# A change to a kernel

A Trainium2 kernel in raw Bass. Each change is traced through the code before it is run; then its result is given, and at the end why.

## The inputs

From the reference program:

~~~python
kernel_name = 'mk_flamingo_gated_d1_seqx_r4_c8bf11'
~~~

The reference program's inputs, by name, type and shape:

~~~text
x: float32 [4, 512, 512]
itok_BxS_13_99985: int32 [4, 512]
ctx_2048: float32 [4, 512, 512]
g_xattn: float32 [1]
g_ffn: float32 [1]
L0_ffn_ln1_w: float32 [512]
L0_ffn_ln2_w: float32 [512]
L0_ffn_Wq: float32 [512, 512]
L0_ffn_Wk: float32 [512, 512]
L0_ffn_Wv: float32 [512, 512]
L0_ffn_Wo: float32 [512, 512]
L0_ffn_A: float32 [512, 16]
L0_ffn_B: float32 [16, 2048]
L0_ffn_W_in_base: float32 [2048, 512]
L0_ffn_W_up_base: float32 [2048, 512]
L0_ffn_W_down: float32 [512, 2048]
~~~

## The kernel

This version passes the check below. Parts that the changes do not touch are left out, as marked.

~~~python
from contextlib import ExitStack
import concourse.bass as bass
from concourse import mybir
F32 = mybir.dt.float32
F32R = mybir.dt.float32r
I32 = mybir.dt.int32
ALU = mybir.AluOpType
ACT = mybir.ActivationFunctionType
AXX = mybir.AxisListType.X
P = 128
NB, S, D = 4, 512, 512
T = NB * S
DT = D // P
TT = S // P
NT = T // P
E = 4
PER_EXPERT = 25000 // E
ITEMS = T // P + E - 1
EW = DT * D
H, HD, R = 16, 32, 16
QH = P // HD
NQ = H // QH
F = 2048
NCH = F // P
CW = 2 * DT * P
LN_EPS, RMS_EPS = 1e-5, 1e-6
MASKED = -1e30
SCALE = float(HD) ** -0.5
MOD_SCALE = 0.1
HI, LO = 0, 1
Q_LO, Q_HI, K_HI, K_LO = range(4)
GATE, UP, YS, QKB, ATT = (0, 6), (3, 7), (1, 2, 4, 5), 3, 7
SCORE = {3: (0, 0, 0), 2: (1, 0, 512), 0: (1, 384, 896), 1: (2, 0, 1024)}
# ... lines 34 to 46 stand in the diff
NS = len(RING)
GROUPS = ((0,), (1, 2), (3, 4), (5, 6), (7, 8, 9), (10, 11, 12, 13), (14, 15, 16, 17, 18))
GROUP_OF = {i: g for g, items in enumerate(GROUPS) for i in items}
IC = 20
FIRST_ITEMS = TT + E - 1
# ... lines 52 to 59 stand in the diff
    with ctx:
        def sb(name, shape, dt=F32):
            return ctx.enter_context(nc.sbuf_tensor(name, shape, dt))
        def sem(name):
# ... lines 64 to 73 left out
        prob = [flat[:, 4096 + PACKED * k:4096 + PACKED * (k + 1)] for k in range(2)]
        vp = flat[:, 6656:6656 + TT * H * R].rearrange("p (t h r) -> p t h r", t=TT, h=H)
# ... lines 76 to 90 left out
        braw = stream[0:R, 0, 0:F]
        hT = sb("hT", [P, 2, DT, S], F32R)
        hTf = hT[:, :, :, :].rearrange("p a d t -> p (a d t)")
        inv_rhs = hTf[:, 0:NT * IC].rearrange("p (t i) -> p t i", t=NT)
        inv_lhs = hTf[:, 1024:1024 + NT * P].rearrange("p (t c) -> p t c", t=NT)
        wqs = sb("wqs", [P, 2, 2, DT, P], F32R)
        stack = sb("stack", [3 * HD, 2, 2, S], F32R)
        vw = sb("vw", [P, 2, DT, H * R], F32R)
# ... lines 99 to 107 stand in the diff
        ones = sb("ones", [P, P])
        xi = sb("xi", [P, D])
        tri = xi[:, 0:P]
        sil = sb("sil", [P, S])
        act_sb = sb("act_sb", [P, S])
        ysb = sb("ysb", [P, D])
        araw = sb("araw", [P, DT, R])
# ... lines 115 to 152 left out
        bchunk = sb("bchunk", [96, 2, P], F32R)
        asc = sb("asc", [P, DT, R])
        itab = sb("itab", [1, IC], I32)
        st = sb("st", [P, 8 * 6])
# ... lines 157 to 163 stand in the diff
        rc = ysb[:, 320:448].rearrange("p (m e t) -> p m e t", m=2, e=E)
        jf = ysb[:, 448:512].rearrange("p (e t) -> p e t", e=E)
        reach = sil[:, 0:256].rearrange("p (b e t) -> p b e t", b=TT, e=E)
        cnt = sil[:, 256:384].rearrange("p (m c) -> p m c", m=2)
        cum, exc = sil[:, 384:448], sil[:, 448:512]
        haT, att_low, att_sum, zrow = xi[0:R, :], ysb[0:R, :], act_sb[0:R, :], sil[0:R, :]
        bank = [ctx.enter_context(nc.psum_tensor(f"bank{k}", [P, 512], F32)) for k in range(8)]
# ... lines 171 to 174 left out
        const_ok, iota_ok, bd_zero = sem("const_ok"), sem("iota_ok"), sem("bd_zero")
        pool_own, dve_own, act_own = sem("pool_own"), sem("dve_own"), sem("act_own")
        onehot_ok, ranks_ok, index_ok, items_ok = sem("onehot_ok"), sem("ranks_ok"), sem("index_ok"), sem("items_ok")
        rows_ok, place_ok, inv_ok, issued = (sem(n) for n in ("rows_ok", "place_ok", "inv_ok", "issued"))
        zeros_ok, bst_zero = sem("zeros_ok"), sem("bst_zero")
# ... lines 180 to 187 left out
        y_done, y_copied, y_stored = sem("y_done"), sem("y_copied"), sem("y_stored")
        x1_in, y_in, res_out, res_in = sem("x1_in"), sem("y_in"), sem("res_out"), sem("res_in")
        ln_ok, hb_ok, fin_ok = sem("ln_ok"), sem("hb_ok"), sem("fin_ok")
        hb_turned, ht_hi, ht_lo = sem("hb_turned"), sem("ht_hi"), sem("ht_lo")
        vp_done, vpa_ok, vpb_ok = sem("vp_done"), sem("vpa_ok"), sem("vpb_ok")
        ha_done, ha_low, ha_ok = sem("ha_done"), sem("ha_low"), sem("ha_ok")
        wq_hi, wq_lo = sem("wq_hi"), sem("wq_lo")
        qk_done, qk_hi, qk_lo = sem("qk_done"), sem("qk_hi"), sem("qk_lo")
        stk = [sem(f"stk{k}") for k in range(2)]
        vst_hi, vst_lo = sem("vst_hi"), sem("vst_lo")
        s_done, nb_ok, exp_ok = sem("s_done"), sem("nb_ok"), sem("exp_ok")
        pn_ok, pn_act, pn_pool = sem("pn_ok"), sem("pn_act"), sem("pn_pool")
        p_turned, pt_hi, pt_lo, pv_done = sem("p_turned"), sem("pt_hi"), sem("pt_lo"), sem("pv_done")
# ... lines 201 to 203 left out
        cg_hi, cg_lo, cd_hi, cd_lo = (sem(n) for n in ("cg_hi", "cg_lo", "cd_hi", "cd_lo"))
# ... lines 205 to 208 left out
        def prob_rows(par, qt):
            at = SCORE[qt][2]
            return prob[par][:, at:at + P * (qt + 1)]
        def gu_view(cols):
            return cols.rearrange("p (m d f) -> p m d f", m=2, d=DT)
        def loads_of(b, c):
            half = c // 2
# ... lines 216 to 228 left out
        def _(sp):
# ... lines 230 to 249 left out
            def load_y(b):
                rows = y_tiles[bass.ds(b, 1)]
# ... lines 252 to 260 left out
            def load_stack(b, q, j):
                g = b * NQ + q
                if j == 0:
                    sp.wait_ge(qk_lo, g * 2 + 2)
                    if q:
                        sp.wait_ge(s_done, g * (3 * QH) - 3)
                elif q == 0 and j == 1:
                    pass
                else:
                    sp.wait_ge(s_done, g * (3 * QH) + (j - 1) * 3)
                rows = slice(HD * j, HD * j + HD)
                for k, (a, c) in enumerate(((Q_HI, K_HI), (Q_LO, K_HI), (Q_HI, K_LO))):
                    sp.dma_start(stack[HD * k:HD * k + HD, j % 2, :, :].bitcast(F32),
                                 qk[rows, q % 2, a:c + 1:c - a, :].bitcast(F32)).then_inc(stk[j % 2], 16)
            def load_x(b):
                rows = x_tiles[bass.ds(b, 1)]
                sp.wait_ge(p_turned, b * (H * 3))
                sp.dma_start(x1, rows).then_inc(x1_in, 16)
            def store_residual(b):
                rows = res_tiles[bass.ds(b, 1)]
                sp.wait_ge(ln_own, (b + 1) * K_LN)
                sp.dma_start(rows, x1).then_inc(res_out, 16)
            def load_residual(b, first=False):
                rows = res_tiles[bass.ds(b, 1)]
                if not first:
                    sp.wait_ge(out_in, b * 16)
                sp.dma_start(xt, rows).then_inc(res_in, 16)
            def load_next(b):
                for par in range(2):
                    cols = wmlp[:, par:par + 1, :]
                    sp.wait_ge(cg_lo, b * NCH + NCH - 1 + par)
                    sp.dma_start(stream[:, par, 0:CW], cols[:, :, 0:CW]).then_inc(cg_in[par], 16)
                    sp.wait_ge(cd_lo, b * NCH + NCH - 1 + par)
                    sp.dma_start(stream[:, par, CW:CW + D], cols[:, :, CW:CW + D]).then_inc(cd_in[par], 16)
            def store_before(b):
                rows = out_tiles[bass.ds(b - 1, 1)]
                sp.wait_ge(fin_out, b + 1)
                sp.dma_start(rows, xt).then_inc(out_in, 16)
            def batch(b, more, first=False):
                for j in range(2):
                    load_stack(b, 0, j)
                if not first:
                    store_before(b)
                for j in range(2, QH):
                    load_stack(b, 0, j)
                if not first:
                    load_residual(b)
                for q in range(1, NQ):
                    for j in range(QH):
                        load_stack(b, q, j)
                if more:
                    load_y(b + 1)
                    load_x(b + 1)
                with sp.Fori(1, NCH // 2) as c2:
                    for par in range(2):
                        load_chunk(b, c2 * 2 + par, par)
                if more:
                    store_residual(b + 1)
                if more:
                    load_next(b)
                else:
                    for tt in range(TT):
                        sp.wait_ge(fin_out, b + 2 + tt)
                        sp.dma_start(out_tiles[b, :, tt, :], xt[:, tt, :]).then_inc(out_in, 16)
            sp.wait_ge(vw_mm, DT)
            sp.wait_ge(y_stored, 16 * FIRST_ITEMS)
# ... lines 327 to 331 left out
            sp.wait_ge(res_out, 16)
            sp.wait_ge(xn_ok, 16)
            load_residual(0, first=True)
            sp.wait_ge(y_stored, 16 * ITEMS)
            for b in range(NB):
                batch(b, b < NB - 1, first=b == 0)
            sp.wait_ge(out_in, (NB - 1 + TT) * 16)
        @block.gpsimd
        def _(pool):
            g = nc.gpsimd
            g.memset(ident[:, :], 0.0).then_inc(pool_own, 1)
            g.memset(ones[:, :], 1.0).then_inc(pool_own, 1)
            pool.wait_ge(pool_own, 2)
            g.affine_select(out=tri[:, :], in_=ones[:, :], compare_op=ALU.is_gt, fill=0.0,
                            base=0, pattern=[[1, P]], channel_multiplier=-1).then_inc(const_ok, 1)
            g.affine_select(out=ident[:, :], in_=ident[:, :], compare_op=ALU.not_equal, fill=1.0,
                            base=0, pattern=[[-1, P]], channel_multiplier=1).then_inc(const_ok, 1)
            g.iota(iot[:, 0:P], [[1, P]], base=P, channel_multiplier=0).then_inc(pool_own, 1)
            g.iota(iot[:, P:P + IC], [[1, IC]], base=0, channel_multiplier=0).then_inc(pool_own, 1)
            g.iota(iot[:, P + IC:P + IC + NT], [[P, NT]], base=P - T, channel_multiplier=1).then_inc(pool_own, 1)
            g.iota(iot[:, P + IC + NT:P + IC + NT + 1], [[0, 1]], base=T, channel_multiplier=1).then_inc(pool_own, 1)
            g.iota(iot[:, P + IC + NT + 1:], [[1, E]], base=1 - E, channel_multiplier=0).then_inc(pool_own, 1)
# ... lines 354 to 369 stand in the diff
            def weights_low(b, q, which):
                pool.wait_ge(wq_hi, (b * NQ + q) * 2 + which + 1)
                g.tensor_tensor(wqs[:, LO, which, :, :], wqk_v[:, which, :, q * P:q * P + P],
                                wqs[:, HI, which, :, :].bitcast(F32), ALU.subtract).then_inc(wq_lo, 1)
            def gather(i):
                if i >= NS:
                    pool.wait_ge(xn_ok, i - NS + 1)
                elif RING[i] < 8:
# ... lines 378 to 380 left out
            def scatter(i):
                pool.wait_ge(y_copied, i + 1)
                g.indirect_dma_start(ys, bass.IndirectOffsetOnAxis(ap=sidx[:, i:i + 1], axis=0),
                                     ysb[:, :], None).then_inc(y_stored, 16)
# ... lines 385 to 394 left out
            g.memset(apad[:, :, :].bitcast(F32), 0.0).then_inc(pool_own, 1)
            pool.wait_ge(a_in, 16)
            pool.wait_ge(small_in, 32)
            for dt in range(DT):
                ins = g.tensor_scalar(asc[:, dt, :], araw[:, dt, :], lns[:, 1, dt:dt + 1], None, ALU.mult)
# ... lines 400 to 408 stand in the diff
                turn(i)
            pool.wait_ge(wqk_in, 16)
            for dt in range(DT):
                turn(5 + dt)
# ... lines 413 to 415 left out
            for i in range(5 + DT, ITEMS):
# ... lines 417 to 420 left out
            def normalise(n):
                pool.wait_ge(rr_ok, n + 1)
                for qt in NORM_POOL:
                    rows = prob_rows(n % 2, qt)
                    g.tensor_scalar(rows, rows, rr[:, n % 2, qt:qt + 1], None, ALU.mult).then_inc(pn_pool, 1)
# ... lines 426 to 442 left out
        def _(pe):
            def split_product(dst, lhs, rhs, tiles, start=True, stop=True, skip=False):
                n = len(PARTS) * tiles
                i = 0
                for k in range(tiles):
                    for pl, pr in PARTS:
                        mm = pe.matmul(dst, lhs(pl, k), rhs(pr, k), start=start and i == 0,
# ... lines 450 to 452 left out
            pe.wait_ge(const_ok, 2)
# ... lines 454 to 457 left out
            def out_products(ct):
                for dt in range(DT):
                    mm = pe.matmul(bank[1][:, ct * R:ct * R + R],
                                   wo_raw[:, dt * D + ct * P:dt * D + ct * P + P], araw[:, dt, :],
                                   start=dt == 0, stop=dt == DT - 1)
                mm.then_inc(woa_ok, 1)
            def value_products(dt):
                for ct in range(DT):
                    mm = pe.matmul(bank[2 + dt // 2][:, 256 * (dt % 2) + 64 * ct:256 * (dt % 2) + 64 * ct + 64],
                                   wv_raw[:, ct * D + dt * P:ct * D + dt * P + P],
                                   bd[:, ct, :, :].rearrange("p h r -> p (h r)"), start=True, stop=True)
                mm.then_inc(vw_mm, 1)
# ... lines 470 to 474 left out
            for t in range(NT):
                pe.wait_ge(place_ok, t // (NT // OC_PARTS) + 1)
                mm = pe.matmul(bank[0][:, 128:128 + IC], inv_lhs[:, t, :], inv_rhs[:, t, :],
                               start=t == 0, stop=t == NT - 1)
            mm.then_inc(inv_ok, 1)
# ... lines 480 to 485 left out
            XB, HB, AB, YB = 4, 5, 6, 7
            wflat = wr
            def turn_x(i, first=False):
# ... lines 489 to 491 left out
                for k in range(DT):
                    mm = pe.transpose(bank[XB][:, k * P:k * P + P], xi[:, k * P:k * P + P], ident[:, :])
                mm.then_inc(x_turned, 1)
# ... lines 495 to 500 left out
            def turn_act(i, first=False):
# ... lines 502 to 504 left out
                for k in range(DT):
                    mm = pe.transpose(bank[AB][:, k * P:k * P + P], act_sb[:, k * P:k * P + P], ident[:, :])
                mm.then_inc(a_turned, 1)
# ... lines 508 to 539 left out
            def turn_rows(b, tiles, to=ROWS):
                pe.wait_ge(hb_ok, b * TT + TT)
                for dt in tiles:
                    for tt in range(TT):
                        mm = pe.transpose(bank[to[dt]][:, tt * P:tt * P + P], hb[:, tt, dt * P:dt * P + P],
                                          ident[:, :])
                    mm.then_inc(hb_turned, 1)
# ... lines 547 to 551 left out
            last = ITEMS - 1
            with pe.Fori(E + 1, last - 2) as i:
                item_step(i)
            for i in (last - 2, last - 1):
                item_step(i)
                if i == last - 2:
                    pe.wait_ge(prep_ok, 1)
                for dt in (0, 1) if i == last - 2 else (2, 3):
                    turn_rows(0, (dt,), FIRST_ROWS)
            first_product(weight_of(last), last)
            second_product(weight_of(last - 1), last - 1)
# ... lines 563 to 574 stand in the diff
                mm = split_product(bank[to][:, :], lambda p, k: wqs[:, p, which, at + k, :],
                                   lambda p, k: hT[:, p, at + k, :], tiles,
                                   start=half != 1, stop=half != 0, skip=half is not None)
                if half != 0:
                    mm.then_inc(qk_done, 1)
# ... lines 580 to 607 stand in the diff
                scores_second(n, par, first)
            def turn(n, par, kt, qt):
                bk, col, _ = TURNED[kt]
                src = SCORE[qt][2] + kt * P
                mm = pe.transpose(bank[bk][:, col + (qt - kt) * P:col + (qt - kt) * P + P],
                                  prob[par][:, src:src + P], ident[:, :])
                if qt == TT - 1 and kt != 1:
                    mm.then_inc(p_turned, 1)
            def turn_tiles(n, par, kt, first=False):
                if not first and kt != 3:
                    pe.wait_ge(pt_lo, (n - 1) * 3 + PART_OF[kt])
                for qt in range(kt, TT):
                    turn(n, par, kt, qt)
# ... lines 621 to 623 left out
                pe.wait_ge(pn_pool, (n + 1) * len(NORM_POOL))
            def stack_loads(b, head):
                return (b * (H // 2) + head // 2) * 48 + 48
            def project_part(b, head):
# ... lines 628 to 633 stand in the diff
                def attend(kt, part):
                    _, _, at = TURNED[kt]
                    at_row = 64 * (j // 2) + R * (j % 2)
                    return pe.matmul(bank[ATT][0:3 * R, kt * P:S], vst[:, q % 2, kt, at_row:at_row + 3 * R],
                                     pts[:, j % 2, part, at:at + S - kt * P], start=head == 0 and kt == 0 and part == HI, stop=False,
                                     skip_group_check=True)
                if j == 0:
                    pe.wait_ge(vst_lo, b * NQ + q + 1)
                if head < H - 1:
                    wait_probs(n + 1)
# ... lines 644 to 675 stand in the diff
                            pe.wait_ge(pt_lo, n * 3 + PART_OF[kt])
                        attend(kt, HI)
                        mm = attend(kt, LO)
                    mm.then_inc(pv_done, 1)
            def gate_product(par):
                split_product(bank[GATE[par]][:, :], lambda p, k: wch[:, par, p, k * P:k * P + P],
                              lambda p, k: hT[:, p, k, :], DT, stop=False)
# ... lines 683 to 685 left out
            def up_product(par):
                split_product(bank[UP[par]][:, :], lambda p, k: wch[:, par, p, (DT + k) * P:(DT + k) * P + P],
                              lambda p, k: hT[:, p, k, :], DT).then_inc(u_done, 1)
            def up_part(par, part):
                n = DT * len(PARTS) // UP_PARTS
                for i in range(part * n, part * n + n):
                    k, (pl, pr) = i // len(PARTS), PARTS[i % len(PARTS)]
                    mm = pe.matmul(bank[UP[par]][:, :], wch[:, par, pl, (DT + k) * P:(DT + k) * P + P],
                                   hT[:, pr, k, :], start=i == 0, stop=i == DT * len(PARTS) - 1,
                                   skip_group_check=True)
                if part == UP_PARTS - 1:
                    mm.then_inc(u_done, 1)
            def gate_up(b, c, par):
                n = b * NCH + c
                pe.wait_ge(cg_hi, n + 1)
                pe.wait_ge(cg_lo, n + 1)
# ... lines 702 to 705 left out
            def down(b, c, par, by_tile=False, first=False):
# ... lines 707 to 709 left out
                for tt in range(TT):
                    mm = split_product(bank[YS[tt]][:, :], lambda p, k: actr[:, par, p, tt * P:tt * P + P],
                                       lambda p, k: wch[:, par, p, CW:CW + D], 1, start=first, stop=False, skip=True)
                    if by_tile or tt == TT - 1:
                        mm.then_inc(d_done, 1)
            def values(tiles):
                for tt in tiles:
                    mm = split_product(bank[VALUES[tt // 2]][:, 256 * (tt % 2):256 * (tt % 2) + 256],
                                       lambda p, k: hT[:, p, k, tt * P:tt * P + P],
                                       lambda p, k: vw[:, p, k, :], DT)
                mm.then_inc(vp_done, 1)
            def batch(b, more):
                pe.wait_ge(ht_lo, b * 4 + 4)
                project(b, 0, 0, FIRST_QK[0])
# ... lines 724 to 757 stand in the diff
                pe.wait_ge(at_sum, b + 1)
                up_product(1)
                pe.wait_ge(zs_ok, b + 1)
                modulate(0)
# ... lines 762 to 764 left out
                with pe.Fori(1, NCH // 2 - 1) as c2:
# ... lines 766 to 772 left out
                if more:
                    pe.wait_ge(gu_ok, b * NCH + NCH - 1)
                    turn_rows(b + 1, (0, 1))
                down(b, NCH - 2, 0)
                if more:
                    pe.wait_ge(gu_ok, (b + 1) * NCH)
                    turn_rows(b + 1, (2, 3))
                down(b, NCH - 1, 1, by_tile=not more)
            for b in range(NB):
                batch(b, b < NB - 1)
        @block.scalar
        def _(act):
            a = nc.scalar
            def copy(dst, src):
                return a.activation(dst, src, ACT.Copy)
            def expert_high(e):
# ... lines 789 to 795 stand in the diff
                 zeros.unsqueeze(1).to_broadcast([96, S // P, P])).then_inc(zst_zero, 1)
            expert_high(0)
            expert_high(1)
            act.wait_ge(bd_zero, 1)
            act.wait_ge(woa_ok, DT)
            woa = bank[1][:, 0:DT * R].rearrange("p (c r) -> p c r", c=DT)
            for h in range(QH):
                rows = slice(HD * h, HD * h + HD)
                ins = copy(bd[rows, :, h, :], woa[rows, :, :])
# ... lines 805 to 807 left out
            act.wait_ge(const_ok, 2)
            a.activation(warm[:, :], ones[:, 0:1], ACT.Silu).then_inc(act_own, 1)
            def normalise_rows(i):
# ... lines 811 to 813 left out
                a.activation(xi[:, :], ring(i), ACT.Identity, bias=lmb[:, i:i + 1],
                             scale=lma[:, i:i + 1]).then_inc(xn_ok, 1)
            def x_high(i):
# ... lines 817 to 819 left out
                copy(xTs[:, HI, :], bank[4][:, :]).then_inc(xt_hi, 1)
# ... lines 821 to 825 left out
            def act_high(i):
# ... lines 827 to 829 left out
                copy(aTs[:, HI, :], bank[6][:, :]).then_inc(at_hi, 1)
            def copy_y(i):
                act.wait_ge(y_done, i + 1)
                if i:
                    act.wait_ge(y_stored, i * 16)
                copy(ysb[:, :], bank[7][:, :]).then_inc(y_copied, 1)
            def values_high():
                act.wait_ge(vw_mm, DT)
                for dt in range(DT):
                    a.activation(vw[:, HI, dt, :], bank[2 + dt // 2][:, 256 * (dt % 2):256 * (dt % 2) + 256],
                                 ACT.Copy, scale=lns[:, 0, dt:dt + 1]).then_inc(vw_hi, 1)
            def split_wqk(b, q):
                for which in range(2):
                    copy(wqs[:, HI, which, :, :], wqk_v[:, which, :, q * P:q * P + P]).then_inc(wq_hi, 1)
            def split_qk(b, q, which, at=QKB):
                n = b * NQ + q
                act.wait_ge(qk_done, n * 2 + which + 1)
                if which == 0 and q >= 2:
                    for k in range(2):
# ... lines 849 to 860 stand in the diff
                a.activation(rows, rows, ACT.Copy, scale=rr[:, par, NORM_ACT:NORM_ACT + 1]).then_inc(pn_act, 1)
            def values_high_of(b, q):
                if q < 2:
                    act.wait_ge(vpa_ok, b + 1)
                    act.wait_ge(vpb_ok, b + 1)
                else:
                    act.wait_ge(pv_done, (b * NQ + q - 1) * QH)
                copy(vst_v[:, q % 2, :, :, HI, :], vp_v[:, :, 2 * q:2 * q + 2, :]).then_inc(vst_hi, 1)
            def head_step(b, q, j):
                n = (b * NQ + q) * QH + j
                if q < NQ - 1 or j < QH - 1:
# ... lines 872 to 878 stand in the diff
                for i, (bk, w, at) in enumerate(TURNED_BANKS):
                    act.wait_ge(p_turned, n * 3 + i + 1)
                    copy(pts[:, j % 2, HI, at:at + w], bank[bk][:, 0:w]).then_inc(pt_hi, 1)
                    if i == 0 and (q < NQ - 1 or j < QH - 1):
                        normalise(n + 1, (j + 1) % 2)
            def split_gate_up(b, c, par):
                act.wait_ge(cg_in[par], loads_of(b, c))
                raw, dst = gu_view(stream[:, par, 0:CW]), gu_view(wch[:, par, HI, 0:CW])
                for dt in range(DT):
                    ins = a.activation(dst[:, :, dt, :], raw[:, :, dt, :], ACT.Copy, scale=lns[:, 1, dt:dt + 1])
                ins.then_inc(cg_hi, 1)
            def down_high(b, c, par):
                act.wait_ge(cd_in[par], loads_of(b, c))
                copy(wch[:, par, HI, CW:CW + D], stream[:, par, CW:CW + D]).then_inc(cd_hi, 1)
            def chunk_step(b, c, par, more=True, first=False):
# ... lines 894 to 899 left out
                copy(actr[:, par, HI, :], act_sb[:, :]).then_inc(gu_hi, 1)
                if more:
                    split_gate_up(b, c + 2, par)
            def norm_rows(b, j):
                act.wait_ge(ln_ok, b + 1)
                a.activation(hbf[:, bass.ds(j * D, D)], x1f[:, bass.ds(j * D, D)], ACT.Identity,
                             bias=lnb[:, bass.ds(j, 1)], scale=lna[:, bass.ds(j, 1)]).then_inc(hb_ok, 1)
            def rows_high(b, tiles=range(DT), at=ROWS):
                for dt in tiles:
                    act.wait_ge(hb_turned, b * 4 + dt + 1)
                    copy(hT[:, HI, dt, :], bank[at[dt]][:, :]).then_inc(ht_hi, 1)
            def batch(b, more):
                split_qk(b, 0, 0, FIRST_QK[0])
# ... lines 913 to 923 stand in the diff
                act.wait_ge(res_out, (b + 1) * 16)
# ... lines 925 to 936 stand in the diff
                act.wait_ge(z_ok, b + 1)
                act.wait_ge(zst_zero, 1)
                copy(zst[0:R, :], zrow)
                copy(zst[64:64 + R, :], zrow).then_inc(zs_hi, 1)
                for par in range(2):
                    chunk_step(b, par, par, first=True)
                if more:
                    with act.Fori(1, NORM_AT) as c2:
# ... lines 945 to 962 left out
            def low_rank_high(row):
                act.wait_ge(bst_zero, 1)
                act.wait_ge(b_in, 16)
                copy(bst[row:row + R, :], braw).then_inc(bst_hi, 1)
# ... lines 967 to 995 left out
            last = ITEMS - 1
# ... lines 997 to 1006 left out
        def _(dve):
# ... lines 1008 to 1086 left out
            v.tensor_scalar(gidx[:, :], bank[0][:, 128:128 + IC], own_row, float(T - 1), ALU.add, ALU.min).then_inc(index_ok, 1)
# ... lines 1088 to 1117 left out
            def expert_low(e):
                dve.wait_ge(exp_hi, e + 1)
                v.tensor_tensor(wr[:, LO, e * EW:(e + 1) * EW], expert_raw(e),
                                wr[:, HI, e * EW:(e + 1) * EW].bitcast(F32), ALU.subtract).then_inc(exp_lo, 1)
# ... lines 1122 to 1125 left out
            def item_factors(g):
                n, at = len(GROUPS[g]), GROUPS[g][0]
                arg, half, root, ta, carrier = (nm[:, k, 0:n] for k in range(5))
# ... lines 1129 to 1139 left out
                for k in range(3):
                    link(v.tensor_tensor(ta, root, root, ALU.mult))
                    link(v.tensor_tensor(ta, ta, half, ALU.mult))
                    to = root if k < 2 else lma[:, at:at + n]
# ... lines 1144 to 1150 left out
            def gated(i):
                dve.wait_ge(h_silu, i + 1)
                v.tensor_tensor(act_sb[:, :], bank[5][:, :], sil[:, :], ALU.mult).then_inc(h_gated, 1)
# ... lines 1154 to 1162 left out
            def values_low():
                dve.wait_ge(vw_hi, DT)
                for dt in range(DT):
                    ins = v.scalar_tensor_tensor(
                        out=vw[:, LO, dt, :], in0=bank[2 + dt // 2][:, 256 * (dt % 2):256 * (dt % 2) + 256],
                        scalar=lns[:, 0, dt:dt + 1], in1=vw[:, HI, dt, :].bitcast(F32), op0=ALU.mult, op1=ALU.subtract)
                ins.then_inc(prep_ok, 1)
            def low(dst, src, high, done):
                v.tensor_tensor(dst, src, high.bitcast(F32), ALU.subtract).then_inc(done, 1)
# ... lines 1172 to 1184 stand in the diff
                dve.wait_ge(rr_ok, n + 1)
                rows = prob_rows(par, NORM_DVE)
                v.tensor_scalar(rows, rows, rr[:, par, NORM_DVE:NORM_DVE + 1], None, ALU.mult).then_inc(pn_ok, 1)
            def values_low_of(b, q):
                dve.wait_ge(vst_hi, b * NQ + q + 1)
                low(vst_v[:, q % 2, :, :, LO, :], vp_v[:, :, 2 * q:2 * q + 2, :], vst_v[:, q % 2, :, :, HI, :], vst_lo)
            def head_step(b, q, j):
                one_more, two_more = q < NQ - 1 or j < QH - 1, q < NQ - 1 or j < QH - 2
                n = (b * NQ + q) * QH + j
                if one_more:
                    normalise(n + 1, (j + 1) % 2)
# ... lines 1196 to 1202 stand in the diff
                if q == 0 and j == 0:
                    values_low_of(b, 0)
                elif j == 2 and q < NQ - 1:
                    values_low_of(b, q + 1)
            def gate_up_low(b, c, par):
                dve.wait_ge(cg_hi, b * NCH + c + 1)
                raw, high, dst = (gu_view(t) for t in (stream[:, par, 0:CW], wch[:, par, HI, 0:CW], wch[:, par, LO, 0:CW]))
# ... lines 1210 to 1212 left out
                v.tensor_copy(bchunk[:, par, :], bst[:, bass.ds(c * P, P)].bitcast(F32)).then_inc(cg_lo, 1)
            def down_low(b, c, par):
                dve.wait_ge(cd_hi, b * NCH + c + 1)
                low(wch[:, par, LO, CW:CW + D], stream[:, par, CW:CW + D], wch[:, par, HI, CW:CW + D], cd_lo)
            def chunk_step(b, c, par, more=True, first=False):
# ... lines 1218 to 1222 left out
                v.tensor_tensor(act_sb[:, :], bank[UP[par]][:, :], sil[:, :], ALU.mult).then_inc(gu_ok, 1)
# ... lines 1224 to 1228 left out
            def x1_tile(b, j):
# ... lines 1230 to 1232 left out
                rows = x1f[:, bass.ds(j * D, D)]
                v.scalar_tensor_tensor(out=rows, in0=hbf[:, bass.ds(j * D, D)], scalar=tg[:, 0:1], in1=rows,
                                       op0=ALU.mult, op1=ALU.add).then_inc(ln_own, 1)
                dve.wait_ge(ln_own, b * K_LN + j * 2 + 1)
                v.bn_stats(st[:, bass.ds(j * 6, 6)], rows).then_inc(ln_own, 1)
# ... lines 1238 to 1269 left out
            def residual(b, j):
                rows = x1f[:, bass.ds(j * D, D)]
                factor, term = nr[:, bass.ds(j + 8 * SM, 1)], nr[:, bass.ds(j + 8 * T2, 1)]
                dve.wait_ge(hb_ok, b * TT + j + 1)
                v.tensor_scalar(rows, rows, factor, term, ALU.mult, ALU.add).then_inc(ln_own, 1)
            def rows_low(b, tiles=range(DT), at=ROWS):
                for dt in tiles:
                    dve.wait_ge(ht_hi, b * 4 + dt + 1)
                    low(hT[:, LO, dt, :], bank[at[dt]][:, :], hT[:, HI, dt, :], ht_lo)
            def batch(b, more):
# ... lines 1280 to 1300 stand in the diff
                v.scalar_tensor_tensor(out=zrow, in0=att_low, scalar=MOD_SCALE, in1=haT,
                                       op0=ALU.mult, op1=ALU.mult).then_inc(z_ok, 1)
                dve.wait_ge(zs_hi, b + 1)
                low(zst[32:32 + R, :], zrow, zst[0:R, :], zs_ok)
                for par in range(2):
                    chunk_step(b, par, par, first=True)
                if more:
                    with dve.Fori(1, 1 + TT // 2) as c2:
# ... lines 1309 to 1330 left out
                if more:
                    dve.wait_ge(d_done, (b + 1) * NCH)
                for tt in range(TT):
                    if not more:
                        dve.wait_ge(d_done, (b + 1) * NCH + tt)
# ... lines 1336 to 1354 left out
            for i in range(1, ITEMS - 1):
# ... lines 1356 to 1397 left out
                elif i in (15, 16):
                    residual(0, 2 * (i - 15))
                    residual(0, 2 * (i - 15) + 1)
                elif i == ITEMS - 2:
                    rows_low(0, (0, 1), FIRST_ROWS)
            rows_low(0, (2, 3), FIRST_ROWS)
            last = ITEMS - 1
            gated(last)
# ... lines 1406 to 1414 stand in the diff
    import numpy as np
    from concourse.bass_utils import run_bass_kernel_spmd
    def c(a):
        return np.ascontiguousarray(a)
# ... lines 1419 to 1422 left out
    wi, wu = (np.asarray(w).reshape(NCH, P, DT, P).transpose(3, 0, 2, 1).reshape(P, NCH, DT * P)
# ... lines 1424 to 1444 left out
~~~

## The check

Each version is built for the chip and then run in the instruction-level simulator with its race detector on. The run must end, and the outputs must be finite and agree with the reference within bounds. A version can fail by a data race, a semaphore race, a deadlock, NaN or inf, wrong values, a read of memory that it has not written, or a refusal by the build. The simulator fills memory that was never written with NaN and refuses most reads of bytes that still belong to an earlier tile. The race detector takes semaphore waits and drains, with what follows from them, as order. Queue order serves between TensorE's matmuls and transposes, except in the row-tile case below; on another engine it does not order a compute instruction's write after an earlier compute instruction's read, whatever the distance. It also counts as data races, when nothing orders them, two engines on one PSUM bank and 32-partition quadrant, reads included; two matmuls from different row tiles of one tiling mode into one bank and quadrant; and two Pool instructions in which different Q7 cores both read or both write the same 16 partitions, the cores being counted from each operand's start partition. A wait on an engine's compute instruction covers its earlier compute instructions. Most reads of SBUF or PSUM bytes last written under another tensor's name are refused, padding included.

## Change 1, to the kernel above

~~~diff
--- before.py
+++ after.py
@@ -34,13 +34,13 @@
 ROWS = (0, 3, 6, 7)
 FIRST_ROWS = (0, 1, 2, 3)
 FIRST_QK = (6, 3)
-VALUES, LOW_RANK = (6, 4), 5
+VALUES, SECOND_K, LOW_RANK = (6, 7), 5, 2
 TURNED = {0: (4, 0, 0), 1: (5, 0, 512), 3: (5, 384, 896), 2: (6, 0, 1024)}
 PACKED = 1280
 NORM_DVE, NORM_ACT, NORM_POOL = 3, 0, (1, 2)
 TURN_ORDER = (2, 1, 3, 0)
 TURNED_BANKS = ((6, 256, 1024), (5, 512, 512), (4, 512, 0))
-COPY_AT = {(0, 0): (1, 1), (0, 2): (2, 0), (1, 0): (2, 1), (1, 2): (3, 0), (2, 0): (3, 1)}
+COPY_AT = {(0, 2): (2, 0), (1, 0): (2, 1), (1, 2): (3, 0), (2, 0): (3, 1)}
 WEIGHTS_AT = {(0, 0): (2, 1), (0, 2): (3, 0), (1, 0): (3, 1)}
 PART_OF = {2: 1, 1: 2, 3: 2, 0: 3}
 RING = (12, 13, 14, 15, 0, 1, 2, 3)
@@ -52,8 +52,8 @@
 OC_PARTS = 4
 K_LN = 2 * TT + (13 + 12) + TT
 NORM_AT = 4
-UP_PARTS = 6
-UP_FROM = H - 1 - UP_PARTS
+UP_PARTS, UP_FROM = 4, 9
+LOW_RANK_FROM = H - 3
 PARTS = ((HI, HI), (LO, HI), (HI, LO))
 def build(nc, x, ids, wexp, wov, amat, bmat, ln, gates, wqk, wmlp, out):
     ctx = ExitStack()
@@ -99,9 +99,7 @@
         apad = sb("apad", [P, DT, P], F32R)
         zst = sb("zst", [96, S], F32R)
         bst = sb("bst", [96, F], F32R)
-        identr = sb("identr", [P, P], F32R)
-        maskr = sb("maskr", [P, 2 * P], F32R)
-        zeror = sb("zeror", [P, P], F32R)
+        masks = sb("masks", [P, S])
         actr = sb("actr", [P, 2, 2, S], F32R)
         xTs, aTs = actr[:, 0], actr[:, 1]
         ident = sb("ident", [P, P])
@@ -157,7 +155,7 @@
         mv = sb("mv", [P, 8, 2])
         nr = sb("nr", [P, 8 * 8])
         nri = sb("nri", [P, 8], I32)
-        nb = sb("nb", [P, 4])
+        nb = sb("nb", [P, 2, 4])
         rs = sb("rs", [P, 2, 4])
         rr = sb("rr", [P, 2, 4])
         oa = ysb[:, 0:NT * IC].rearrange("p (t i) -> p t i", t=NT)
@@ -354,16 +352,11 @@
             pool.wait_ge(pool_own, 7)
             g.tensor_copy(iof[:, :], iot[:, 0:P + IC + NT + 1]).then_inc(iota_ok, 1)
             g.tensor_copy(shift[:, 0, :], iot[:, P + IC + NT + 1:]).then_inc(iota_ok, 1)
-            g.memset(zeror[:, :].bitcast(F32), 0.0).then_inc(zeros_ok, 1)
+            g.memset(masks[:, :], 0.0).then_inc(zeros_ok, 1)
             g.memset(bd[:, :, :, :], 0.0).then_inc(bd_zero, 1)
-            g.memset(act_sb[:, 0:P], 0.0).then_inc(pool_own, 1)
-            pool.wait_ge(pool_own, 8)
-            g.affine_select(out=act_sb[:, 0:P], in_=act_sb[:, 0:P], compare_op=ALU.is_ge, fill=MASKED,
+            pool.wait_ge(zeros_ok, 1)
+            g.affine_select(out=masks[:, S - P:S], in_=masks[:, S - P:S], compare_op=ALU.is_ge, fill=MASKED,
                             base=0, pattern=[[-1, P]], channel_multiplier=1).then_inc(const_ok, 1)
-            pool.wait_ge(const_ok, 3)
-            g.tensor_copy(identr[:, :], ident[:, :]).then_inc(const_ok, 1)
-            g.tensor_copy(maskr[:, 0:P], act_sb[:, 0:P])
-            g.tensor_copy(maskr[:, P:2 * P], act_sb[:, 0:P]).then_inc(const_ok, 1)
             def weights_high(b, q, which):
                 pool.wait_ge(qk_done, (b * NQ + q - 1) * 2 + which + 1)
                 g.tensor_copy(wqs[:, HI, which, :, :], wqk_v[:, which, :, q * P:q * P + P]).then_inc(wq_hi, 1)
@@ -400,9 +393,9 @@
             ins.then_inc(pool_own, 1)
             pool.wait_ge(items_ok, 1)
             turn(0)
+            pool.wait_ge(pool_own, 9)
+            g.tensor_copy(apad[:, :, 0:R], asc[:, :, :]).then_inc(pool_own, 1)
             pool.wait_ge(pool_own, 10)
-            g.tensor_copy(apad[:, :, 0:R], asc[:, :, :]).then_inc(pool_own, 1)
-            pool.wait_ge(pool_own, 11)
             g.tensor_tensor(apad[:, :, 32:32 + R], asc[:, :, :], apad[:, :, 0:R].bitcast(F32),
                             ALU.subtract).then_inc(apad_ok, 1)
             for i in range(1, 5):
@@ -563,12 +556,12 @@
             turn_act(last)
             second_product(weight_of(last), last)
             pe.wait_ge(apad_ok, 1)
-            pe.wait_ge(const_ok, 5)
+            pe.wait_ge(const_ok, 3)
             def project(b, q, which, to=QKB, half=None):
                 n = b * NQ + q
                 if half != 1:
                     pe.wait_ge(wq_lo, n * 2 + which + 1)
-                    if q:
+                    if q and to == QKB:
                         pe.wait_ge(qk_lo, n * 2 + which)
                 tiles = DT if half is None else DT // 2
                 at = tiles if half == 1 else 0
@@ -580,28 +573,24 @@
             def score_rows(par, qt, start):
                 bk, col, _ = SCORE[qt]
                 w = P * (qt + 1)
-                pe.matmul(bank[bk][:, col:col + w], stack[:, par, 0, qt * P:qt * P + P],
-                          stack[:, par, 1, 0:w], start=start, stop=False, skip_group_check=True)
-            def mask(bk, at, n):
-                pe.matmul(bank[bk][:, at:at + P * n], identr[:, :], maskr[:, 0:P * n],
-                          start=False, stop=True, skip_group_check=True).then_inc(s_done, 1)
+                mm = pe.matmul(bank[bk][:, col:col + w], stack[:, par, 0, qt * P:qt * P + P],
+                               stack[:, par, 1, 0:w], start=start, stop=True, skip_group_check=True)
+                if qt != 2:
+                    mm.then_inc(s_done, 1)
             def scores_last(n, par, loads, first=False):
                 pe.wait_ge(stk[par], loads)
                 if not first:
-                    pe.wait_ge(exp_ok, n * 4 - 3)
+                    pe.wait_ge(nb_ok, n * 4 - 3)
                 score_rows(par, 3, True)
-                mask(0, 3 * P, 1)
             def scores_middle(n, par, first=False):
                 if not first:
-                    pe.wait_ge(exp_ok, n * 4 - 1)
+                    pe.wait_ge(nb_ok, n * 4 - 1)
                 score_rows(par, 2, True)
                 score_rows(par, 0, False)
-                mask(1, 2 * P, 2)
             def scores_second(n, par, first=False):
                 if not first:
-                    pe.wait_ge(exp_ok, n * 4)
+                    pe.wait_ge(nb_ok, n * 4)
                 score_rows(par, 1, True)
-                mask(2, P, 1)
             def scores(n, par, loads, first=False):
                 scores_last(n, par, loads, first)
                 scores_middle(n, par, first)
@@ -628,6 +617,26 @@
                 q, j = head // QH, head % QH
                 if q < NQ - 2:
                     project(b, q + 2, j // 2, half=j % 2)
+            def low_rank_part(b, half):
+                if half == 0:
+                    pe.wait_ge(nb_ok, (b + 1) * H * 4)
+                for k in (2 * half, 2 * half + 1):
+                    for part in (HI, LO):
+                        mm = pe.matmul(bank[LOW_RANK][:, :], apad[:, k, :], hT[:, part, k, :],
+                                       start=k == 0 and part == HI, stop=k == DT - 1 and part == LO,
+                                       skip_group_check=True)
+                if half == 1:
+                    mm.then_inc(ha_done, 1)
+            def filling(b, head):
+                project_part(b, head + 1)
+                if head == UP_FROM:
+                    pe.wait_ge(qk_lo, (b + 1) * (NQ * 2))
+                    pe.wait_ge(cg_hi, b * NCH + 1)
+                    pe.wait_ge(cg_lo, b * NCH + 1)
+                if UP_FROM <= head < UP_FROM + UP_PARTS:
+                    up_part(0, head - UP_FROM)
+                elif head >= LOW_RANK_FROM:
+                    low_rank_part(b, head - LOW_RANK_FROM)
             def head_step(b, q, j):
                 n = (b * NQ + q) * QH + j
                 head, other = q * QH + j, (j + 1) % 2
@@ -644,32 +653,23 @@
                     for kt in TURN_ORDER:
                         turn_tiles(n + 1, other, kt)
                 if head < H - 3:
-                    pe.wait_ge(exp_ok, (n + 3) * 4 - 1)
+                    pe.wait_ge(nb_ok, (n + 3) * 4 - 1)
                     score_rows(other, 2, True)
                     score_rows(other, 0, False)
                 if head < H - 1:
                     first, second, third, last = (0, 1, 3, 2) if head == 0 else TURN_ORDER
                     attend(first, HI)
                     if head < H - 3:
-                        mask(1, 2 * P, 2)
-                        pe.wait_ge(exp_ok, (n + 3) * 4)
+                        pe.wait_ge(nb_ok, (n + 3) * 4)
                         score_rows(other, 1, True)
-                        mask(2, P, 1)
                     attend(first, LO)
-                    for kt in (second, third):
+                    for kt in (second, third, last):
                         attend(kt, HI)
-                        attend(kt, LO)
-                    attend(last, HI)
-                    project_part(b, head + 1)
-                    if head >= UP_FROM:
-                        if head == UP_FROM:
-                            pe.wait_ge(qk_lo, (b + 1) * (NQ * 2))
-                            pe.wait_ge(cg_hi, b * NCH + 1)
-                            pe.wait_ge(cg_lo, b * NCH + 1)
-                        up_part(0, head - UP_FROM)
+                        mm = attend(kt, LO)
+                    mm.then_inc(pv_done, 1)
                     if head < H - 4:
                         scores_last(n + 4, j % 2, stack_loads(b, head + 4))
-                    attend(last, LO).then_inc(pv_done, 1)
+                    filling(b, head)
                 else:
                     for kt in TURN_ORDER:
                         if kt != 3:
@@ -724,34 +724,27 @@
                 pe.wait_ge(y_copied, ITEMS)
                 project(b, 0, 1, FIRST_QK[1])
                 pe.wait_ge(fin_out, b + 1)
-                for k in range(DT):
-                    for part in (HI, LO):
-                        mm = pe.matmul(bank[LOW_RANK][:, :], apad[:, k, :], hT[:, part, k, :],
-                                       start=k == 0 and part == HI, stop=k == DT - 1 and part == LO)
-                mm.then_inc(ha_done, 1)
                 pe.wait_ge(qk_lo, b * (NQ * 2) + 1)
                 values((0, 1))
-                pe.wait_ge(qk_lo, b * (NQ * 2) + 2)
+                project(b, 1, 0)
                 scores(b * H, 0, stack_loads(b, 0), first=True)
-                project(b, 1, 0)
+                project(b, 1, 1, SECOND_K)
                 scores(b * H + 1, 1, stack_loads(b, 1))
                 values((2, 3))
-                project(b, 1, 1)
+                scores(b * H + 2, 0, stack_loads(b, 2))
                 wait_probs(b * H)
                 pe.wait_ge(vpa_ok, b + 1)
                 turn_tiles(b * H, 0, 2, first=True)
-                pe.wait_ge(ha_ok, b + 1)
+                pe.wait_ge(qk_lo, b * (NQ * 2) + 4)
                 turn_tiles(b * H, 0, 1, first=True)
                 turn_tiles(b * H, 0, 3, first=True)
-                pe.wait_ge(vpb_ok, b + 1)
                 turn_tiles(b * H, 0, 0, first=True)
-                scores(b * H + 2, 0, stack_loads(b, 2))
                 project_part(b, 0)
                 scores_last(b * H + 3, 1, stack_loads(b, 3))
                 for q in range(NQ):
                     for j in range(QH):
                         head_step(b, q, j)
-                pe.wait_ge(exp_ok, (b + 1) * H * 4)
+                pe.wait_ge(nb_ok, (b + 1) * H * 4)
                 gate_product(0)
                 pe.wait_ge(cg_hi, b * NCH + 2)
                 pe.wait_ge(cg_lo, b * NCH + 2)
@@ -789,7 +782,7 @@
                 act.wait_ge(exp_in[e], 16)
                 copy(wr[:, HI, e * EW:(e + 1) * EW], expert_raw(e)).then_inc(exp_hi, 1)
             act.wait_ge(zeros_ok, 1)
-            zeros = zeror[0:96, :].bitcast(F32)
+            zeros = masks[0:96, 0:P]
             copy(bst[:, :].rearrange("p (k c) -> p k c", c=P),
                  zeros.unsqueeze(1).to_broadcast([96, F // P, P])).then_inc(bst_zero, 1)
             copy(zst[:, :].rearrange("p (k c) -> p k c", c=P),
@@ -849,12 +842,11 @@
                         act.wait_ge(stk[k], (n - 1) * 96)
                 copy(qk[:, q % 2, (Q_HI, K_HI)[which], :], bank[at][:, :]).then_inc(qk_hi, 1)
             def exponentials(n, par):
-                for qt, maxima in ((3, 1), (2, 3), (0, 3), (1, 4)):
-                    act.wait_ge(nb_ok, n * 4 + maxima)
-                    bk, col, at = SCORE[qt]
-                    w = P * (qt + 1)
-                    a.activation(prob[par][:, at:at + w], bank[bk][:, col:col + w], ACT.Exp,
-                                 bias=nb[:, qt:qt + 1], accum_out=rs[:, par, qt:qt + 1]).then_inc(exp_ok, 1)
+                for i, qt in enumerate((3, 2, 0, 1)):
+                    act.wait_ge(nb_ok, n * 4 + i + 1)
+                    rows = prob_rows(par, qt)
+                    a.activation(rows, rows, ACT.Exp, bias=nb[:, par, qt:qt + 1], scale=-1.0,
+                                 accum_out=rs[:, par, qt:qt + 1]).then_inc(exp_ok, 1)
             def normalise(n, par):
                 act.wait_ge(rr_ok, n + 1)
                 rows = prob_rows(par, NORM_ACT)
@@ -872,7 +864,7 @@
                     exponentials(n + 1, (j + 1) % 2)
                 if (q, j) in COPY_AT:
                     split_qk(b, *COPY_AT[q, j])
-                if q == 0 and j == 0:
+                if q == 0 and j == 1:
                     values_high_of(b, 0)
                 elif j == 2 and q < NQ - 1:
                     values_high_of(b, q + 1)
@@ -913,11 +905,8 @@
                 split_gate_up(b, 0, 0)
                 split_qk(b, 0, 1, FIRST_QK[1])
                 split_wqk(b, 1)
-                act.wait_ge(ha_done, b + 1)
-                act.wait_ge(y_stored, 16 * ITEMS)
-                copy(att_low, bank[LOW_RANK][32:32 + R, :]).then_inc(ha_low, 1)
                 split_gate_up(b, 1, 1)
-                act.wait_ge(const_ok, 5)
+                act.wait_ge(const_ok, 3)
                 a.activation(warm[:, :], ones[:, 0:1], ACT.Exp).then_inc(act_own, 1)
                 act.wait_ge(vp_done, b * 2 + 1)
                 copy(vp[:, 0:2, :, :].rearrange("p t h r -> p (t h r)"), bank[VALUES[0]][:, :]).then_inc(vpa_ok, 1)
@@ -925,12 +914,17 @@
                 exponentials(b * H, 0)
                 split_qk(b, 1, 0)
                 normalise(b * H, 0)
+                split_qk(b, 1, 1, SECOND_K)
                 for q in range(NQ):
                     for j in range(QH):
                         head_step(b, q, j)
                 for par in range(2):
                     down_high(b, par, par)
+                act.wait_ge(ha_done, b + 1)
+                act.wait_ge(y_stored, 16 * ITEMS)
+                copy(att_low, bank[LOW_RANK][32:32 + R, :]).then_inc(ha_low, 1)
                 act.wait_ge(pv_done, (b + 1) * H)
+                act.wait_ge(ha_ok, b + 1)
                 copy(att_low, bank[ATT][32:32 + R, :]).then_inc(at_low, 1)
                 act.wait_ge(at_sum, b + 1)
                 a.activation(att_low, att_sum, ACT.Tanh).then_inc(mod_ok, 1)
@@ -1172,13 +1166,16 @@
             def qk_low(b, q, which, at=QKB):
                 dve.wait_ge(qk_hi, (b * NQ + q) * 2 + which + 1)
                 low(qk[:, q % 2, (Q_LO, K_LO)[which], :], bank[at][:, :], qk[:, q % 2, (Q_HI, K_HI)[which], :], qk_lo)
-            def maxima(n):
+            def maxima(n, par, first=False):
+                if not first:
+                    dve.wait_ge(p_turned, (n - 1) * 3)
                 for i, qts in enumerate(((3,), (2, 0), (1,))):
                     dve.wait_ge(s_done, n * 3 + i + 1)
                     for qt in qts:
                         bk, col, _ = SCORE[qt]
-                        v.reduce_max(nb[:, qt:qt + 1], bank[bk][:, col:col + P * (qt + 1)], AXX,
-                                     negate=True).then_inc(nb_ok, 1)
+                        v.tensor_tensor_reduce(prob_rows(par, qt), bank[bk][:, col:col + P * (qt + 1)],
+                                               masks[:, S - P * (qt + 1):S], -1.0, 3.0e38, ALU.add, ALU.min,
+                                               nb[:, par, qt:qt + 1]).then_inc(nb_ok, 1)
             def normalise(n, par):
                 dve.wait_ge(exp_ok, n * 4 + 4)
                 v.reciprocal(rr[:, par, :], rs[:, par, :]).then_inc(rr_ok, 1)
@@ -1196,7 +1193,11 @@
                 if (q, j) in COPY_AT:
                     qk_low(b, *COPY_AT[q, j])
                 if two_more:
-                    maxima(n + 2)
+                    maxima(n + 2, j % 2)
+                if q == 0 and j == 0:
+                    dve.wait_ge(vp_done, b * 2 + 2)
+                    v.tensor_copy(vp[:, 2:4, :, :].rearrange("p t h r -> p (t h r)"),
+                                  bank[VALUES[1]][:, :]).then_inc(vpb_ok, 1)
                 for i, (bk, w, at) in enumerate(TURNED_BANKS):
                     dve.wait_ge(pt_hi, n * 3 + i + 1)
                     low(pts[:, j % 2, LO, at:at + w], bank[bk][:, 0:w], pts[:, j % 2, HI, at:at + w], pt_lo)
@@ -1280,21 +1281,20 @@
                 for which in range(2):
                     qk_low(b, 0, which, FIRST_QK[which])
                 gate_up_low(b, 0, 0)
-                dve.wait_ge(ha_low, b + 1)
-                v.tensor_tensor(haT, bank[LOW_RANK][0:R, :], att_low, ALU.add).then_inc(ha_ok, 1)
-                maxima(b * H)
+                dve.wait_ge(res_out, (b + 1) * 16)
+                maxima(b * H, 0, first=True)
                 gate_up_low(b, 1, 1)
                 normalise(b * H, 0)
                 qk_low(b, 1, 0)
-                maxima(b * H + 1)
-                dve.wait_ge(vp_done, b * 2 + 2)
-                v.tensor_copy(vp[:, 2:4, :, :].rearrange("p t h r -> p (t h r)"),
-                              bank[VALUES[1]][:, :]).then_inc(vpb_ok, 1)
+                maxima(b * H + 1, 1, first=True)
+                qk_low(b, 1, 1, SECOND_K)
                 for q in range(NQ):
                     for j in range(QH):
                         head_step(b, q, j)
                 for par in range(2):
                     down_low(b, par, par)
+                dve.wait_ge(ha_low, b + 1)
+                v.tensor_tensor(haT, bank[LOW_RANK][0:R, :], att_low, ALU.add).then_inc(ha_ok, 1)
                 dve.wait_ge(at_low, b + 1)
                 v.tensor_tensor(att_sum, bank[ATT][0:R, :], att_low, ALU.add).then_inc(at_sum, 1)
                 dve.wait_ge(mod_ok, b + 1)
@@ -1406,9 +1406,8 @@
             act_low(last)
             dve.wait_ge(y_done, ITEMS)
             v.memset(slot(CARRIER), 0.0).then_inc(fin_out, 1)
-            with dve.Fori(0, NB - 1) as b:
-                batch(b, True)
-            batch(NB - 1, False)
+            for b in range(NB):
+                batch(b, b < NB - 1)
 def kernel(x, itok_BxS_13_99985, ctx_2048, g_xattn, g_ffn, L0_ffn_ln1_w, L0_ffn_ln2_w, L0_ffn_Wq, L0_ffn_Wk,
            L0_ffn_Wv, L0_ffn_Wo, L0_ffn_A, L0_ffn_B, L0_ffn_W_in_base, L0_ffn_W_up_base, L0_ffn_W_down):
     import concourse.bacc as bacc
~~~

### Trace

1. The diff, hunk by hunk.
 - Constants: VALUES (6,4)→(6,7), new SECOND_K=5, LOW_RANK 5→2, COPY_AT loses (0,0).
 - UP_PARTS 4, UP_FROM 9, LOW_RANK_FROM 13.
 - `identr`, `maskr`, `zeror` become `masks` [P,S]; `nb` gains a parity axis.
 - Pool setup: masks built in `masks`, the `act_sb` memset goes, pool_own waits drop by one, const_ok ends at 3.
 - PE: mask matmuls go; s_done moves to score matmuls; exp_ok waits become nb_ok; low-rank work moves to heads 13 and 14; pv_done moves before `scores_last`.
 - PE preamble: SECOND_K, scores of head 2 earlier, ha_ok and vpb_ok waits dropped.
 - ACT: exponentials read `prob` with scale -1; values_high_of moves to head 1; the ha copy moves to the end.
 - DVE: `tensor_tensor_reduce` into `prob`, vpb copy inside head 0, haT at the end, batch loop unrolled.

2. Pool counts. Two memsets and five iotas give pool_own 7; the apad memset is 8, asc 9, so `pool.wait_ge(pool_own, 9)`, copy 10, wait 10. These agree. const_ok: two selects, then the masked select, which follows `pool.wait_ge(zeros_ok, 1)`, so the count of 2 still means the first two.

3. Does ACT's read of `masks[0:96, 0:P]` meet the select? The select writes columns 384..511 and ACT reads 0..127. Disjoint, with the zeros under zeros_ok. DVE has no wait of its own for `const_ok` 3 before reading `masks`, but s_done comes from PE after `pe.wait_ge(const_ok, 3)`. Ordered.

4. Mask values and sign. The select keeps 0 where p-c>=0 and puts -1e30 elsewhere in the last 128 columns. `masks[:, S - P * (qt + 1):S]` has widths 512, 384, 128, 256, each ending in the triangle, matching prob_rows. Output is -(s+m); min from 3.0e38 gives nb=-max. Exp with scale -1 and bias nb gives exp(s+m-max); a masked entry gives 0. One PSUM input and one SBUF input on VectorE; the Trainium skill's PSUM page allows at most one tensor input from PSUM there. The output is fp32 SBUF. The order of scale relative to op0 is taken as after it, the only reading the code's intent fits.

5. s_done and PSUM score banks. Per head: qt 3, then qt 2 (none), qt 0, then qt 1: three increments, as load_stack expects. The qt 0 increment covers qt 2, both in bank 1; matmuls complete in program order per the skill's TensorE page. qt 0 with start False finds bits cleared by qt 2 and overwrites. Reuse waits: nb_ok n*4-3, n*4-1, n*4 are after qt 3, after qt 2 and 0, after qt 1 of head n-1. ACT no longer reads banks 0..2, so DVE's count suffices.

6. `prob` as a DVE destination. Is head n-2 still being transposed? `dve.wait_ge(p_turned, (n - 1) * 3)`: kt 2, 3, 0 increment three per head, so heads up to n-2 are done. For head 2 of batch 0 the wait is 3: head 0. For heads b*H and b*H+1 there is no such wait, and load_x ties x1's load to p_turned, so x1 may share these bytes. `dve.wait_ge(res_out, (b + 1) * 16)` orders the residual store's read, and that load had itself waited on all earlier p_turned. The flat layout is left out, but both rereaders end before this. nb parity: maxima(n+2) follows normalise(n+1), which waits exp_ok of head n+1, after head n's exponentials read nb. Closed.

7. Preamble banks. project(0,0) uses bank 6, (0,1) bank 3. qk_lo b*8+1 frees 6 for values((0,1)). project(1,0) in bank 3 waits qk_lo b*8+2. project(1,1) goes to bank 5, whose previous users are HB for b=0 and YS[3] otherwise; `pe.wait_ge(fin_out, b + 1)` and y_copied cover them. values((2,3)) goes to bank 7: YB is covered by y_copied ITEMS, ROWS by ht_lo b*4+4. Turning kt 2 in bank 6 waits vpa_ok; kt 1 and 3 in bank 5 wait qk_lo b*8+4, which is SECOND_K's low part; kt 0 in bank 4 meets no values now, so the dropped vpb_ok wait is not needed there.

8. Does attend in bank 7 overtake DVE's vpb copy? Head 0 starts with `pe.wait_ge(vst_lo, b * NQ + q + 1)`. vst_lo needs vst_hi, which needs vpb_ok. Ordered.

9. Does that make a cycle? DVE head 0: normalise(1), maxima(2), vpb, low parts of pts, then waits for vst_hi, issued by ACT in head 1. ACT gets there after exponentials(1), pts copies of head 0, and exponentials(2). exponentials(2) needs maxima(2), earlier on DVE; maxima(2) needs head 2 scores and head 0 turned, both in PE's preamble. Head 2's scores need nb_ok of head 1, from maxima(b*H+1), which needs only exponentials(0), qk_low(1,0), both available. No cycle.

10. Steady heads. scores_last(n+4) in PE step n waits DVE step n+1's first maximum. In DVE step 2, qk_low(2,0) precedes it; its projection halves are the preamble and filling(0), before PE step 1's wait. (2,1): filling 1 and 2, needed at step 4 by PE step 3. (3,0): filling 3 and 4, needed at step 6 by PE step 5. (3,1): filling 5 and 6, needed at step 8 by PE step 7. All precede. filling(1) waits qk_lo b*8+5 from DVE step 2, whose maxima(4) needs head 2 turned in PE step 1, and qk_low precedes that anyway. Stack loads for head 4 wait qk_lo b*8+4 and s_done of head 2, both already issued.

11. Tail. up_part at heads 9..12: 12/4=3 matmuls each, bank 3, after qk_lo (b+1)*8. Low rank at heads 13 and 14 in bank 2 after `nb_ok, (b + 1) * H * 4`; maxima(15) runs in DVE step 13, its scores were issued at head 12 and head 13 turned in PE step 12. So no wait on itself. ha_done comes at head 14.

12. The end copies. ACT writes att_low, DVE reads it and raises ha_ok, and ACT waits `ha_ok` before overwriting att_low. haT to zrow on DVE passes through at_low, which follows ha_ok. The down products reuse bank 2 only after PE's at_sum wait, which follows haT. down_low precedes ha_low and needs only cd_hi, raised earlier by ACT. Closed.

13. Unrolling passes integer b to the same body, already used with NB-1. Storage: 2048 bytes leave, 2048 enter, nb adds 16. No printed line names the removed tensors.

14. Nothing found fails. The riskiest access is DVE's write over `prob`, closed by p_turned and by the res_out wait at batch start; next is bank 7 shared by values and attend, closed by vst_lo. The forecast is a pass, with doubt left for the hidden flat layout and the reduce's operand conventions.

Verdict before the run: it passes the check (chance of passing: 77 in 100).

### Result

The version passed the check. It also gave the right result on a Trainium2 chip.

## Why change 1 passed

A near version deadlocked:

~~~text
DeadlockException: Deadlock detected!
simulate(): machine quiescent with 20 timeline(s) still parked — deadlock:
  core 0 I-1349: parked on SemWait { wait: SyncWait { sync_type: semaphore, id: 138, ant_name: Some("xn_ok"), wait_mode: sem_ge_imm, wait_value: Some(6), wait_reg: None }, receive_overhead_ns: 12 }
  core 0 I-6045: parked on SemWait { wait: SyncWait { sync_type: semaphore, id: 159, ant_name: Some("y_stored"), wait_mode: sem_ge_imm, wait_value: Some(32), wait_reg: None }, receive_overhead_ns: 8 }
[cut]
~~~

From that version to this one:

~~~diff
--- before.py
+++ after.py
@@ -394,7 +394,7 @@
             pool.wait_ge(items_ok, 1)
             turn(0)
+            pool.wait_ge(pool_own, 9)
+            g.tensor_copy(apad[:, :, 0:R], asc[:, :, :]).then_inc(pool_own, 1)
             pool.wait_ge(pool_own, 10)
-            g.tensor_copy(apad[:, :, 0:R], asc[:, :, :]).then_inc(pool_own, 1)
-            pool.wait_ge(pool_own, 11)
             g.tensor_tensor(apad[:, :, 32:32 + R], asc[:, :, :], apad[:, :, 0:R].bitcast(F32),
                             ALU.subtract).then_inc(apad_ok, 1)
~~~

The easiest place to break was the count of `pool_own`. Hunk 5 deletes `g.memset(act_sb[:, 0:P], 0.0).then_inc(pool_own, 1)`, so later increments fall by one. Two memsets and five iotas give 7, the `apad` memset 8 and the last `asc` multiply 9. Hunk 6 keeps this right with `pool.wait_ge(pool_own, 9)`; the copy makes 10, met by `pool.wait_ge(pool_own, 10)`. In the kernel before the change the deleted memset supplied the increment that made 10 and 11 reachable.

The near version still waits for 10 before the copy. Only 9 can arrive, and the copy that would make 10 stands behind the wait, so Pool parks after `turn(0)` and never runs `turn(1)`. The rule, from the code, is that a wait on a semaphore that only its own engine raises needs that many increments issued ahead of it.

The message shows the consequence. `y_stored` at 32 fits `copy_y(2)`, which waits `i * 16`, with the second scatter likely inside the unrun `turn(1)`. `xn_ok` at 6 is likely a wait further down the item pipeline. The Pool wait itself is not among the printed lines; the two counts, the only difference between the versions, point to it. The passing version also gave the right result on the chip.

The trace in hindsight. The forecast was right. Step 2 decided it: 7, 8, 9, copy 10. Three side claims are false. Step 9, "which needs only exponentials(0), qk_low(1,0)": `maxima(b*H+1)` also waits `s_done` for that head, and `gate_up_low(b, 1, 1)` stands ahead of it on the queue. Step 11, "its scores were issued at head 12": the qt 3 row of head 15 is issued by `scores_last(n + 4)` in step 11; the rest in step 12. Step 5, "ACT no longer reads banks 0..2", holds for the scores alone: `copy(att_low, bank[LOW_RANK][32:32 + R, :])` now reads bank 2, an access that step 12 orders before the down products. None of the three makes a fault. Step 4's order of scale and operation was a guess, and step 6 rested on the left-out layout of `flat`; the pass settles both for this version.

To carry over. When a change deletes an instruction that increments a counting semaphore, recount every later wait on that semaphore, above all a wait ahead of an increment on the same engine.
